# Two attention layers with routed experts, processed in two token chunks

A Trainium2 kernel in raw Bass, and a series of changes to it. Each change is traced through the code, then its result is given.

The kernel sends 32 token tiles through a first layer of cross-attention, MLP, routing to 64 experts and expert matmuls, and then through a second layer with 16 experts, in two chunks of 16 tiles. Each engine runs its own instruction stream, and counted semaphores order the streams; `Steps` orders dependent Vector instructions by a semaphore of their own. After routing, the Vector engine's `weights`, `slots` and `positions` turn a chunk's selection into weights, a slot table and row positions; Pool then scatters the rows to DRAM, and the experts work through 48 steps of four 128-row blocks per chunk. In a step the Tensor engine transposes and multiplies, the Scalar engine copies and applies Silu, the Vector engine forms `EH` and copies its transpose from bank 5 to `EHT`, and the sync queue loads and stores rows. Buffers such as `A1`, `RT5`, `AW` and the eight PSUM banks are reused by phase, so a wait has to cover the last reader of each region.

## The inputs

The reference program's inputs, by name, type and shape:

~~~text
x: float32 [32, 128, 128]
ctx_1024: float32 [32, 77, 128]
g_xattn: float32 [2]
g_ffn: float32 [2]
L0_xattn_wq: float32 [128, 1024]
L0_xattn_wk: float32 [128, 1024]
L0_xattn_wv: float32 [128, 1024]
L0_xattn_wo: float32 [1024, 128]
L0_xattn_bo: float32 [128]
L0_xattn_w1: float32 [128, 512]
L0_xattn_b1: float32 [512]
L0_xattn_w2: float32 [512, 128]
L0_xattn_b2: float32 [128]
L0_xattn_ln1_g: float32 [128]
L0_xattn_ln1_b: float32 [128]
L0_xattn_ln2_g: float32 [128]
L0_xattn_ln2_b: float32 [128]
L0_ffn_gate_w: float32 [64, 128]
L0_ffn_gate_bias: float32 [64]
L0_ffn_Wg: float32 [64, 88, 128]
L0_ffn_Wu: float32 [64, 88, 128]
L0_ffn_Wd: float32 [64, 128, 88]
L0_ffn_Sg: float32 [176, 128]
L0_ffn_Su: float32 [176, 128]
L0_ffn_Sd: float32 [128, 176]
L1_xattn_Wq: float32 [32, 128]
L1_xattn_bq: float32 [32]
L1_xattn_Wk: float32 [32, 128]
L1_xattn_bk: float32 [32]
L1_xattn_Wv: float32 [128, 128]
L1_xattn_bv: float32 [128]
L1_ffn_scale: float32 [128]
L1_ffn_gate_w: float32 [16, 128]
L1_ffn_gate_b: float32 [16]
L1_ffn_mlp1_w: float32 [16, 256, 128]
L1_ffn_mlp1_b: float32 [16, 256]
L1_ffn_mlp2_w: float32 [16, 128, 128]
L1_ffn_mlp2_b: float32 [16, 128]
~~~

## The kernel

This version passes the check below. Parts that the changes do not touch are left out, as marked.

~~~python
import math
from contextlib import ExitStack
import numpy as np
import concourse.bass as bass
from concourse import mybir
F32 = mybir.dt.float32
BF16 = mybir.dt.bfloat16
I32 = mybir.dt.int32
U32 = mybir.dt.uint32
ALU = mybir.AluOpType
ACT = mybir.ActivationFunctionType
AX_X = mybir.AxisListType.X
P = 128
D = 128
B = 32
NC_CTX = 77
H, DH = 16, 64
INNER = H * DH
MLP = 512
E, NG, EI = 64, 8, 88
TOPK, TOPG = 8, 4
E1, K1 = 16, 4
QK = 32
EPS = 1e-5
CHUNKS = 2
TC = B // CHUNKS
G = 4
GC = TC // G
SLOTS = TC * P * TOPK // P + E
SS = SLOTS // G
ROW = D + E
BIG = 65536.0
GONE = -1e30
LIMIT, ALPHA = 7.0, 1.702
V_LN1G, V_LN1B, V_LN2G, V_LN2B, V_B1, V_SCALE, V_BM1 = 0, 1, 2, 3, 4, 8, 9
V_BQ, V_BK, V_GATES, V_END = 25, 26, 27, 31
R_LN1G, R_LN1B, R_BO, R_B2, R_BV, R_GBIAS, R_GB1, R_END = 0, 128, 256, 384, 512, 640, 704, 720
C_ID, C_UP, C_STEP, C_SLOT, C_HOT = 0, 128, 256, 272, 274
class Steps:
    def __init__(self, sem, eng):
        self.sem, self.eng, self.base, self.k = sem, eng, 0, 0
    def done(self, ins):
        ins.then_inc(self.sem, 1)
        self.k += 1
    def wait(self):
        self.eng.wait_ge(self.sem, self.base + self.k)
    def step(self, ins):
        self.done(ins)
        self.wait()
    def loop(self, lo, hi, body, per):
        start = self.base + self.k
        with self.eng.Fori(lo, hi) as i:
            self.base, self.k = (i - lo) * per + start, 0
            body(i)
            assert self.k == per, self.k
        self.base, self.k = start + (hi - lo) * per, 0
def build(nc, a):
    one = lambda i: bass.ds(i, 1)
    ctx = ExitStack()
    with ctx:
        def sb(name, shape, dt=F32):
            return ctx.enter_context(nc.sbuf_tensor("sb_" + name, shape, dt))
        def sem(name):
            return ctx.enter_context(nc.semaphore(name))
        X = sb("X", [P, B, D])
        Yf = sb("Y", [P, B * D])
        Y = Yf[:, :].rearrange("p (b d) -> p b d", b=B)
        XR = sb("XR", [P, TC, ROW])
        WGU = sb("WGU", [P, E, 2 * EI])
        RW_ = sb("RW", [P, E * D])
        WD = RW_[0:EI, :].rearrange("p (e d) -> p e d", e=E)
        CTX = RW_[0:NC_CTX, 0:B * D].rearrange("p (b d) -> p b d", b=B)
        WVT = RW_[0:DH, B * D:B * D + H * D].rearrange("p (h d) -> p h d", h=H)
        WO = RW_[0:DH, B * D + H * D:B * D + 2 * H * D].rearrange("p (h d) -> p h d", h=H)
        AW = sb("AW", [P, 4096])
        WQ, WK = AW[:, 0:1024], AW[:, 1024:2048]
        WH = AW[:, 2048:4096].rearrange("p (h d) -> p h d", h=H)
# ... lines 78 to 81 left out
        VEC = sb("VEC", [P, V_END])
        ROWS = sb("ROWS", [P, R_END])
        CON = sb("CON", [P, C_HOT])
        TG = sb("TG", [P, 4])
        GWT = sb("GWT", [P, E])
        SGW = sb("SGW", [P, 4, EI])
        SDW = sb("SDW", [EI, 2, D])
        UPB = sb("UPB", [P, P], BF16)
        ONB = sb("ONB", [P, P], BF16)
        SELB = sb("SELB", [P, TC, E], BF16)
        CSB = sb("CSB", [P, TC, E], BF16)
        POS = sb("POS", [P, B * TOPK], U32)
        TE = sb("TE", [P, CHUNKS, 2], I32)
        TER = sb("TER", [1, CHUNKS * SLOTS], I32)
        ZT = sb("ZT", [P, G * D])
        BS = sb("BS", [P, TC, 6])
        BSC = sb("BSC", [P, TC, 6])
        ST = sb("ST", [P, 7, TC])
        BSX = sb("BSX", [P, TC, 6])
        STX = sb("STX", [P, 3, TC])
        STC = sb("STC", [NC_CTX, 2, TC])
        N2 = sb("N2", [P, 2 * H])
        RN = sb("RN", [P, 2 * H])
        NT = sb("NT", [P, 4, E])
        PAUSE = sb("PAUSE", [P, 1])
        PS = ctx.enter_context(nc.psum_tensor("PS", [P, 8, 512], F32))
        ID = CON[:, C_ID:C_ID + P]
        SQQ, SQK, QN, KN, QT, PB, GB = (A1[:, 1024 * i:1024 * (i + 1)] for i in range(7))
        ZC, VN = RT5[0:NC_CTX, 1024:1024 + D], RT5[0:NC_CTX, 1152:1152 + D]
        QNT, KNT = RT5[:, 1280:1280 + D], RT5[:, 1408:1408 + NC_CTX]
        ZERO = RT5[:, 0:ROW]
        HT = A1[:, 0:2048].rearrange("p (c n) -> p c n", c=4)
        XT = A1[:, 2048:2560]
        TMP = A1[:, 2560:3072]
        SIL = A1[0:EI, 3072:4096].rearrange("p (c n) -> p c n", c=2)
        SHH = A1[0:EI, 4096:5120].rearrange("p (c n) -> p c n", c=2)
        RS, RC, RA, RB, RK = (RT5[:, 1024 * i:1024 * (i + 1)] for i in range(5))
        XB = [A1[:, 768 * i:768 * (i + 1)].rearrange("p (t n) -> p t n", t=G) for i in range(4)]
        EXT = A1[:, 3072:3584]
        ESI = A1[:, 3584:3584 + G * EI].rearrange("p (t n) -> p t n", t=G)
        EH = A1[:, 4096:4096 + G * EI].rearrange("p (t n) -> p t n", t=G)
        EHT = [A1[0:EI, 4608 + 512 * i:5120 + 512 * i] for i in range(2)]
        YB = [A1[:, 5632 + 512 * i:6144 + 512 * i].rearrange("p (t n) -> p t n", t=G) for i in range(2)]
        W1E = RT5[:, 0:2048].rearrange("p (e n) -> p e n", e=E1)
        W2E = RT5[:, 2048:4096].rearrange("p (e n) -> p e n", e=E1)
        LW = RT5[:, 4096:5120]
        WQT, WKT, WVT1, GW1 = LW[:, 0:32], LW[:, 32:64], LW[:, 64:192], LW[:, 192:208]
        B2S = LW[0:48, 208:336]
        HOT = XR[:, :, :].rearrange("p t n -> p (t n)")[:, 0:E1 * P // 2].bitcast(BF16)
        HOTF = AW[:, 0:2048]
        GBUF = [Yf[:, 1024 * i:1024 * (i + 1)] for i in range(4)]
        CG = AW[0:NC_CTX, 0:512].rearrange("p (t n) -> p t n", t=G)
        CT = AW[:, 512:512 + G * NC_CTX]
        KP = AW[0:QK, 1024:1024 + G * NC_CTX]
        VP = AW[0:NC_CTX, 1536:2048].rearrange("p (t n) -> p t n", t=G)
        QP = AW[0:QK, 2048:2560]
        ZS = AW[0:NC_CTX, 2560:3072]
        HM = [A1[:, 512 * i:512 * (i + 1)] for i in range(2)]
        SG = [A1[:, 1024 + 512 * i:1536 + 512 * i] for i in range(2)]
        XTL = A1[:, 2048:2560]
        SX = [A1[:, 3072 + 512 * i:3584 + 512 * i] for i in range(2)]
        AT = A1[:, 4096:4608]
        RED = A1[:, 6656:6656 + D]
        LB = WGU[:, :, :].rearrange("p e n -> p (e n)")
        TT, ZB = LB[:, 0:2048], LB[:, 2048:4096]
        RTF = LB[0:48, 4096:6144]
        RTB = LB[:, 6144:7168].bitcast(BF16)
        GL, GO = (LB[:, 7168 + 320 * i:7488 + 320 * i].rearrange("p (t e) -> p t e", t=TC) for i in range(2))
        GM8 = LB[:, 7808:7936].rearrange("p (t e) -> p t e", t=TC)
        GD, GSA, GSB, GSEL = (LB[:, 7936 + 256 * i:8192 + 256 * i] for i in range(4))
        R48 = LB[:, 8960:9728].rearrange("p (t j e) -> p t j e", t=TC, j=3)
        HIB = LB[:, 9728:9856].bitcast(BF16).rearrange("p (t e) -> p t e", t=TC)
        GSUM = LB[:, 9856:9856 + TC]
        xs = [nc.dram_tensor(f"sorted_rows{c}", [SLOTS * P, ROW], F32).ap() for c in range(CHUNKS)]
        ys = [nc.dram_tensor(f"sorted_out{c}", [SLOTS * P, D], F32).ap() for c in range(CHUNKS)]
        te_d = nc.dram_tensor("slot_experts", [CHUNKS, SLOTS], I32).ap()
# ... lines 158 to 189 left out
        def bank(n, k=1, p0=0, p1=P):
            return PS[p0:p1, n:n + k, :].rearrange("p a n -> p (a n)")
        gu_bank = [PS[:, 1 + 2 * u:3 + 2 * u, :].rearrange("p a (c n) -> p (a c) n", c=2) for u in range(2)]
        def chunk_tiles(c):
            return c * TC, (c + 1) * TC
# ... lines 195 to 198 left out
        NGR = B // G
        def t3(x, n=G):
            return x.rearrange("p (t e) -> p t e", t=n)
        def layer2_act(act):
            def attention(c):
                lo, hi = c * GC, (c + 1) * GC
                def projections(g):
                    act.wait_ge(n_t, g + 1)
                    nc.scalar.activation(XTL, bank(0), ACT.Copy).then_inc(n_te, 1)
                    act.wait_ge(n_ct, g + 1)
                    nc.scalar.activation(CT, bank(1)[:, 0:G * NC_CTX], ACT.Copy).then_inc(n_cte, 1)
                    act.wait_ge(n_q, g + 1)
                    nc.scalar.activation(QP, bank(2, 1, 0, QK), ACT.Identity,
# ... lines 212 to 224 left out
            def route(c):
                for i in range(GC):
                    act.wait_ge(n_t2, c * GC + i + 1)
                    nc.scalar.activation(TT[:, i * 512:(i + 1) * 512], bank(i), ACT.Identity,
                                         scale=VEC[:, V_SCALE:V_SCALE + 1]).then_inc(n_t2e, 1)
                act.wait_ge(n_d, c + 1)
                nc.scalar.activation(GSA, GD, ACT.Silu)
                nc.scalar.activation(GSB, GD, ACT.Silu, scale=-1.0).then_inc(n_de, 1)
                for i in range(GC):
                    act.wait_ge(n_rt, c * GC + i + 1)
                    nc.scalar.activation(RTF[:, i * 512:(i + 1) * 512], bank(i, 1, 0, 48), ACT.Copy)
                    nc.scalar.activation(RTB[0:48, i * 512:(i + 1) * 512], bank(i, 1, 0, 48), ACT.Copy).then_inc(n_rte, 1)
            def experts(c):
                lo, hi = c * GC, (c + 1) * GC
                def sums(g):
                    act.wait_ge(l_y, g * E1 + (E1 + 2))
                    nc.scalar.activation(AT, PS[:, one(g % 2 + 4), :].rearrange("p a n -> p (a n)"),
                                         ACT.Copy).then_inc(n_acce, 1)
                def group(g, first=False):
                    for e in range(E1):
                        act.wait_ge(l_hm, g * E1 + (e + 3))
                        act.wait_ge(l_sx, g * E1 + (e + 1))
                        nc.scalar.activation(SG[e % 2], HM[e % 2], ACT.Silu, scale=ALPHA).then_inc(l_sg, 1)
                        if e == 1 and not first:
                            sums(g - 1)
                group(lo, True)
                with act.Fori(lo + 1, hi) as g:
                    group(g)
                sums(hi - 1)
            act.sem_inc(l_sg, 2)
            for c in range(CHUNKS):
                attention(c)
                route(c)
                experts(c)
        def layer2_dve(dve, S, bn, tile_stats, gathered):
            v = nc.vector
            mean, rstd, both, t1, t2 = (ST[:, i, :] for i in range(5))
            sh = [P, TC, D]
            def attention(c):
                lo, hi = c * GC, (c + 1) * GC
                def z(g):
                    for t in range(G):
                        i = (g - lo) * G + t
                        ins = v.tensor_scalar(ZT[:, t * D:(t + 1) * D], X[:, g * G + t, :], mean[:, one(i)],
                                              rstd[:, one(i)], ALU.subtract, ALU.mult)
                    ins.then_inc(n_z, 1)
# ... lines 271 to 278 left out
                def x(g):
                    dve.wait_ge(n_o, g + 1)
                    tiles = bass.ds(g * G, G)
                    v.scalar_tensor_tensor(X[:, tiles, :], t3(bank(6)), TG[:, 2:3], X[:, tiles, :], ALU.mult,
                                           ALU.add).then_inc(n_x, 1)
                    dve.wait_ge(n_x, g + 1)
                    bn(X, BS, ([(g - lo) * G + t for t in range(G)], [g * G + t for t in range(G)]))
# ... lines 286 to 288 left out
                z(lo + 1)
                def body(g):
                    sigmoid(g)
                    dve.wait_ge(n_t, g + 2)
                    z(g + 2)
                    x(g)
                    values(g + 1)
# ... lines 296 to 303 left out
            def route(c):
                lo, hi = c * GC, (c + 1) * GC
                def z(g):
                    for t in range(G):
                        i = (g - lo) * G + t
                        ins = v.tensor_scalar(t3(ZB, TC)[:, i, :], X[:, g * G + t, :], mean[:, one(i)],
                                              both[:, one(i)], ALU.subtract, ALU.mult)
                    ins.then_inc(n_z2, 1)
# ... lines 312 to 318 left out
                dve.wait_ge(n_z2, hi)
                S.wait()
                xc = X[:, c * TC:(c + 1) * TC, :]
                S.step(v.tensor_tensor(xc, xc, t1.unsqueeze(2).to_broadcast(sh), ALU.mult))
# ... lines 323 to 350 left out
            def experts(c):
                lo, hi = c * GC, (c + 1) * GC
                def x(g):
                    dve.wait_ge(n_f, g + 1)
                    tiles = bass.ds(g * G, G)
                    v.scalar_tensor_tensor(X[:, tiles, :], t3(bank(7)), TG[:, 3:4], X[:, tiles, :], ALU.mult, ALU.add).then_inc(l_fin, 1)
                def group(g, first=False):
                    for e in range(E1 + 2):
                        if e < E1:
                            dve.wait_ge(l_h, g * E1 + (e + 1))
                            dve.wait_ge(l_sg, g * E1 + (e + 1))
                            v.tensor_scalar(HM[e % 2], bank(e % 2), VEC[:, V_BM1 + e:V_BM1 + e + 1], LIMIT,
                                            ALU.add, ALU.min).then_inc(l_hm, 1)
                        if e >= 2:
                            k = e - 2
                            dve.wait_ge(l_sg, g * E1 + (k + 3))
                            dve.wait_ge(l_bc, g * E1 + (k + 1))
                            dve.wait_ge(l_y, g * E1 + (k + 1))
                            v.scalar_tensor_tensor(SX[k % 2], SG[k % 2], (LIMIT + 1.0) / ALPHA, bank(2 + k % 2),
                                                   ALU.mult, ALU.mult).then_inc(l_sx, 1)
                        if e == 5 and not first:
                            x(g - 1)
                        if c + 1 < CHUNKS and e >= 6 and e % 3 == 0 and e < 18:
                            r = e // 3 - 2
                            gathered(g * 4 + (TC + r), r, (c + 1) * TC)
                gathers = 2 * G if c + 1 < CHUNKS else 0
                group(lo, True)
                S.loop(lo + 1, hi, group, gathers)
                if gathers:
                    tile_stats(slice(0, TC))
                x(hi - 1)
            dve.wait_ge(ld_hot, 16)
            v.tensor_copy(HOT, HOTF).then_inc(l_dve, 1)
            dve.wait_ge(ld_l, 16 * 7)
            dve.sem_inc(l_hm, 2)
            dve.sem_inc(l_sx, 2)
            for i in range(2):
                dve.wait_ge(e_st[i], 16 * (SS // 2) * CHUNKS)
            S.done(v.memset(RTB, 0.0))
            S.done(v.memset(GL[:, :, E1:E1 + 4], GONE))
# ... lines 391 to 394 left out
        def layer2_pe(pe):
            mm = nc.tensor.matmul
            def attention(c):
                lo, hi = c * GC, (c + 1) * GC
                def projections(g, first=False):
# ... lines 400 to 408 left out
                    pe.wait_ge(n_te, g + 1)
                    mm(bank(2, 1, 0, QK), WQT, XTL, start=True, stop=True).then_inc(n_q, 1)
                    pe.wait_ge(n_cte, g + 1)
                    mm(bank(3, 1, 0, QK)[:, 0:G * NC_CTX], WKT, CT, start=True, stop=True)
# ... lines 413 to 456 left out
            def experts(c):
                lo, hi = c * GC, (c + 1) * GC
                def acc(g):
                    return PS[:, one(g % 2 + 4), :].rearrange("p a n -> p (a n)")
                def cols(x, g):
                    return x[:, bass.ds((g - lo) * 512, 512)]
                def sums(g):
                    pe.wait_ge(n_acce, g + 1)
                    for t in range(G):
                        ins = nc.tensor.transpose(PS[:, 7, t * P:(t + 1) * P], AT[:, t * P:(t + 1) * P], ID)
                    ins.then_inc(n_f, 1)
                def group(g, first=False):
                    for e in range(E1 + 3):
                        if e < E1:
                            pe.wait_ge(l_hm, g * E1 + (e + 1))
                            mm(bank(e % 2), W1E[:, e, :], cols(TT, g), start=True, stop=True).then_inc(l_h, 1)
                        if e == 0:
                            mm(acc(g), B2S, cols(RTF, g), start=True, stop=False)
                        if 2 <= e < E1 + 2:
                            k = e - 2
                            pe.wait_ge(l_sx, g * E1 + (k + 1))
                            mm(bank(2 + k % 2), HOT[:, k * P:(k + 1) * P], cols(RTB, g), start=True,
                               stop=True).then_inc(l_bc, 1)
                        if e >= 3:
                            k = e - 3
                            pe.wait_ge(l_sx, g * E1 + (k + 3))
                            mm(acc(g), W2E[:, k, :], SX[k % 2], start=False, stop=(k == E1 - 1)).then_inc(l_y, 1)
                        if e == 2 and not first:
                            sums(g - 1)
                pe.wait_ge(n_rte, hi)
                group(lo, True)
                with pe.Fori(lo + 1, hi) as g:
                    group(g)
                sums(hi - 1)
            pe.wait_ge(ld_l, 16 * 7)
            pe.wait_ge(l_dve, 1)
            pe.sem_inc(l_y, 2)
# ... lines 494 to 498 left out
        def _(sp):
            for dst, name in ((CON, "con"), (VEC, "vec"), (ROWS, "rows")):
                sp.dma_start(dst[:], a[name]).then_inc(ld_c, 16)
            sp.dma_start(X[:, 0:TC, :], a["x"][:, 0:TC, :]).then_inc(ld_x[0], 16)
            sp.dma_start(CTX[:, 0:TC, :], a["ctx"][:, 0:TC, :]).then_inc(ld_x[0], 16)
# ... lines 504 to 521 left out
            sp.wait_ge(a_y, B + 1)
            sp.dma_start(WD, a["wd"]).then_inc(ld_wd, 16)
            def rows_of(t, step):
                return t[bass.ds(step * (G * P), G * P), :].rearrange("(p t) n -> p t n", p=P)
            for c in range(CHUNKS):
                o = c * SS
                for i in range(2):
                    sp.wait_ge(p_sc[i], 16 * TOPK * (TC // 2) * (c + 1))
                def load(i, r):
                    sp.dma_start(XB[r][:, :, :], rows_of(xs[c], i)).then_inc(e_ld[r], 16)
                def store(i, r):
                    sp.wait_ge(e_ye, o + i + 1)
                    sp.dma_start(rows_of(ys[c], i), YB[r % 2][:, :, :]).then_inc(e_st[r % 2], 16)
                if c == 0:
                    sp.wait_ge(r_x, B // G)
                for i in range(4):
                    if c:
                        sp.wait_ge(e_h, o - 4 + i + 2)
                    load(i, i)
                with sp.Fori(0, SS // 4 - 1) as q:
                    for r in range(4):
                        sp.wait_ge(e_h, q * 4 + (o + r + 2))
                        load(q * 4 + (r + 4), r)
                        store(q * 4 + r, r)
                for r in range(4):
                    store(SS - 4 + r, r)
            sp.wait_ge(l_dve, 1)
            sp.dma_start(CG[:, :, :], a["ctx"][:, 0:G, :]).then_inc(l_cg, 16)
# ... lines 550 to 559 left out
        def _(pool):
            def rows(c):
                if c:
                    for i in range(2):
                        pool.wait_ge(p_sc[i], 16 * TOPK * (TC // 2) * c)
                with pool.Fori(c * GC, (c + 1) * GC) as g:
                    pool.wait_ge(r_z, g + 1)
                    dst = XR[:, bass.ds(g * G - c * TC, G), 0:D]
                    nc.gpsimd.tensor_copy(dst, ZT[:, :].rearrange("p (t d) -> p t d", t=G)).then_inc(r_zc, 1)
            def scatter(c):
                pool.wait_ge(t_rw, c + 1)
                pool.wait_ge(r_zc, (c + 1) * GC)
                pool.wait_ge(zeroed, 16 * CHUNKS)
# ... lines 573 to 586 left out
            def gather(c):
                lo, hi = chunk_tiles(c)
                for i in range(2):
                    pool.wait_ge(e_st[i], 16 * (SS // 2) * (c + 1))
                for b in range(lo, hi):
                    r = b % 4
# ... lines 593 to 605 left out
        def _(act):
            S = Steps(astep, act)
            act.wait_ge(ld_c, 48)
            nc.scalar.activation(TG[:], VEC[:, V_GATES:V_GATES + 4], ACT.Tanh).then_inc(gates, 1)
            for i in range(4):
                act.wait_ge(wh_mm, i + 1)
                nc.scalar.activation(AW[:, 2048 + 512 * i:2560 + 512 * i], bank(1 + i), ACT.Copy).then_inc(wh_ok, 1)
            def attention(c):
                lo, hi = chunk_tiles(c)
# ... lines 615 to 627 left out
                def roots(b, j):
                    act.wait_ge(a_n2, b * 2 + (1 + j))
                    h = slice(j * H, (j + 1) * H)
                    nc.scalar.activation(RN[:, h], N2[:, h], ACT.Sqrt).then_inc(a_rt, 1)
                def out2(ready, done, dst, b):
                    act.wait_ge(ready, b + 1)
                    nc.scalar.activation(dst, bank(5, 2), ACT.Copy).then_inc(done, 1)
                def g_out(b, j):
                    act.wait_ge(a_g, b * 2 + (1 + j))
                    nc.scalar.activation(GB[:, 512 * j:512 * (j + 1)], bank(5 + j), ACT.Copy).then_inc(a_ge, 1)
                qk_in(lo)
                q_sq(lo)
# ... lines 640 to 672 left out
            def route(c):
                lo, hi = c * GC, (c + 1) * GC
                def z_out(g):
                    act.wait_ge(r_t, g + 1)
                    nc.scalar.activation(XT, bank(0), ACT.Copy).then_inc(r_te, 1)
                def silus(g):
                    for n in range(2):
                        act.wait_ge(r_gu, g * 2 + (n + 1))
                        nc.scalar.activation(SIL[:, n, :], bank(1 + 2 * n, 1, 0, EI), ACT.Silu).then_inc(r_si, 1)
                z_out(lo)
                silus(lo)
# ... lines 684 to 688 left out
                act.wait_ge(t_rank, c + 1)
                nc.scalar.activation(RA, bank(5, 2), ACT.Copy)
                nc.scalar.activation(NT[:, 1, :], bank(7)[:, 0:E], ACT.Copy).then_inc(t_rout, 1)
            def experts(c):
                o = c * SS
                def x_out(i):
                    act.wait_ge(e_t, o + i + 1)
                    nc.scalar.activation(EXT, bank(0), ACT.Copy).then_inc(e_te, 1)
                def silu(i, u):
                    act.wait_ge(e_gu, o + i + 1)
                    act.wait_ge(e_h, o + i + 1)
                    nc.scalar.activation(ESI, gu_bank[u][:, :, 0:EI], ACT.Silu).then_inc(e_si, 1)
                def y_out(i, u, first=False):
                    act.wait_ge(e_y, o + i + 1)
                    if not first:
                        act.wait_ge(e_st[u], i * 8 + (16 * (o // 2) - 8 * u))
                    nc.scalar.activation(YB[u][:, :, :].rearrange("p t n -> p (t n)"), bank(6 + u),
                                         ACT.Copy).then_inc(e_ye, 1)
                x_out(0)
                silu(0, 0)
                x_out(1)
                silu(1, 1)
                x_out(2)
                def body(i, r, first=False):
                    x_out(i + 2)
                    silu(i + 1, (r + 1) % 2)
                    y_out(i - 1, (r - 1) % 2, first)
                body(1, 1, c == 0)
                body(2, 2, c == 0)
                if c == 0:
                    act.wait_ge(t_rw, CHUNKS)
                    for dst, name in ((W1E, "w1e"), (W2E, "w2e"), (WQT, "wqT1"), (WKT, "wkT1"), (WVT1, "wvT1"),
                                      (GW1, "gw1"), (B2S, "b2s")):
                        act.dma_start(dst, a[name]).then_inc(ld_l, 16)
                    act.dma_start(HOTF, a["hot"]).then_inc(ld_hot, 16)
                with act.Fori(0, (SS - 8) // 4) as q:
                    for r in range(4):
                        body(q * 4 + (3 + r), 3 + r)
                i = 3 + (SS - 8)
                while i + 2 < SS:
                    body(i, i % 4)
                    i += 1
                silu(SS - 1, 1)
                y_out(SS - 3, 1)
                y_out(SS - 2, 0)
                y_out(SS - 1, 1)
            for c in range(CHUNKS):
                attention(c)
                mlp(c)
                route(c)
            for c in range(CHUNKS):
# ... lines 740 to 742 left out
        def _(dve):
            v = nc.vector
            S = Steps(dstep, dve)
# ... lines 746 to 754 left out
            dve.wait_ge(gates, 1)
            def rsqrt(dst, src, tmp):
                S.step(v.tensor_scalar(tmp.bitcast(I32), src.bitcast(I32), 1, None, ALU.logical_shift_right))
                S.step(v.tensor_scalar(dst.bitcast(I32), tmp.bitcast(I32), -1, 0x5F3759DF, ALU.mult, ALU.add))
# ... lines 759 to 762 left out
            def norms(stats, mean, inv, work, twice=False):
# ... lines 764 to 775 left out
                rsqrt(inv[:, 0:n], w[:, 0:n], t[:, 0:n])
            def bn(src, dst, places):
                v.memset(PAUSE[:], 0.0)
                for i, j in zip(*places):
                    ins = v.bn_stats(dst[:, i, :], src[:, j, :])
                S.done(ins)
            mean, rstd = ST[:, 0, :], ST[:, 1, :]
            k = slice(0, NC_CTX)
            def tile_stats(tiles, rms=False):
                S.wait()
                norms(BS[:, tiles, :], mean[:, tiles], ST[:, 1:3, tiles], ST[:, 3:7, tiles], rms)
            def first_stats():
                def four(q):
                    for j in range(G):
                        v.bn_stats(BSX[:, q * G + j, :], X[:, q * G + j, :])
                        ins = v.bn_stats(BSC[k, q * G + j, :], CTX[:, q * G + j, :])
                    S.done(ins)
                S.loop(0, TC // G, four, 1)
            def attention_stats():
                S.wait()
                norms(BSX, STX[:, 0, :], STX[:, 1:3, :], ST[:, 3:7, :], True)
                norms(BSC[k], STC[:, 0, :], STC[:, 1:2, :], ST[k, 3:7, :])
            def attention(c):
# ... lines 799 to 801 left out
                def z(b):
                    i = b - lo
                    v.tensor_scalar(ZT[:, 0:D], X[:, b, :], meanx[:, one(i)], bothx[:, one(i)], ALU.subtract, ALU.mult)
                    v.tensor_scalar(ZC, CTX[:, b, :], meanc[:, one(i)], rstdc[:, one(i)],
                                    ALU.subtract, ALU.mult).then_inc(a_z, 1)
                def next_z(b):
                    dve.wait_ge(a_t, b)
                    z(b)
# ... lines 810 to 817 left out
                def vn(b):
                    i = b - lo
                    S.step(v.tensor_scalar(VN, CTX[:, b, :], meanc[:, one(i)], rstdc[:, one(i)],
                                           ALU.subtract, ALU.mult))
                    S.step(v.tensor_tensor(VN, VN, ROWS[k, R_LN1G:R_LN1G + D], ALU.mult))
                    v.tensor_tensor(VN, VN, ROWS[k, R_LN1B:R_LN1B + D], ALU.add).then_inc(a_vn, 1)
                def normalise(b, j, n, squares, src, dst, done):
                    h = slice(j * H, (j + 1) * H)
                    dve.wait_ge(a_sq, b * 2 + (1 + j))
                    v.tensor_reduce(N2[0:n, h], squares.rearrange("p (h d) -> p h d", h=H), AX_X,
                                    ALU.add).then_inc(a_n2, 1)
                    dve.wait_ge(a_rt, b * 2 + (1 + j))
                    S.step(v.tensor_scalar(RN[0:n, h], RN[0:n, h], 1e-12, None, ALU.max))
                    S.step(v.reciprocal(RN[0:n, h], RN[0:n, h]))
                    v.tensor_tensor(dst.rearrange("p (h d) -> p h d", h=H), src.rearrange("p (h d) -> p h d", h=H),
                                    RN[0:n, h].unsqueeze(2).to_broadcast([n, H, DH]), ALU.mult).then_inc(done, 1)
                def queries(b):
                    normalise(b, 0, P, SQQ, bank(1, 2), QN, a_qn)
                def keys(b):
                    normalise(b, 1, NC_CTX, SQK[k, :], bank(3, 2, 0, NC_CTX), KN[k, :], a_kn)
                def y(b):
                    dve.wait_ge(a_o, b + 1)
                    v.tensor_tensor(Y[:, b, :], bank(7)[:, 0:D], Y[:, b, :], ALU.add).then_inc(a_y, 1)
                    dve.wait_ge(a_y, b + 2)
                    bn(Y, BS, ([b - lo], [b]))
                z(lo)
                vn(lo)
                if c:
                    weights()
                    slots(c - 1)
                    positions(c - 1)
                queries(lo)
                keys(lo)
                next_z(lo + 1)
                def body(b, last=False):
                    if not last:
                        next_z(b + 2)
                    if c + 1 < CHUNKS:
                        next_stats(b)
                    residual(b)
                    queries(b + 1)
                    dve.wait_ge(a_p, b + 1)
                    vn(b + 1)
                    keys(b + 1)
                    if last:
                        residual(b + 1)
                        if c:
                            dve.wait_ge(r_z, c * GC)
                        tile_stats(slice(0, TC - 2))
                    y(b)
                if c + 1 < CHUNKS:
                    dve.wait_ge(ld_x[c + 1], 32)
                S.loop(lo, hi - 2, body, 10 if c + 1 < CHUNKS else 9)
                body(hi - 2, True)
                if c + 1 < CHUNKS:
                    next_stats(hi - 1)
                y(hi - 1)
            def mlp(c):
                lo, hi = c * GC, (c + 1) * GC
                def z(g):
                    for t in range(G):
                        i = (g - lo) * G + t
                        ins = v.tensor_scalar(ZT[:, t * D:(t + 1) * D], Y[:, g * G + t, :], mean[:, one(i)],
                                              rstd[:, one(i)], ALU.subtract, ALU.mult)
                    ins.then_inc(m_z, 1)
# ... lines 883 to 897 left out
                if c + 1 < CHUNKS:
                    attention_stats()
                def body(g):
                    dve.wait_ge(m_t, g + 2)
                    z(g + 2)
                    x(g)
# ... lines 904 to 908 left out
            def route(c):
                lo, hi = c * GC, (c + 1) * GC
                if c:
                    for i in range(2):
                        dve.wait_ge(p_sc[i], 16 * TOPK * (TC // 2) * c)
                else:
                    dve.wait_ge(zeroed, 16 * CHUNKS)
                def z(g):
                    for t in range(G):
                        i = (g - lo) * G + t
                        ins = v.tensor_scalar(ZT[:, t * D:(t + 1) * D], X[:, g * G + t, :], mean[:, one(i)],
                                              rstd[:, one(i)], ALU.subtract, ALU.mult)
                    ins.then_inc(r_z, 1)
                def rest(g):
# ... lines 923 to 925 left out
                    for n in range(2):
                        dve.wait_ge(r_si, g * 2 + (n + 1))
                        v.tensor_tensor(SHH[:, n, :], SIL[:, n, :], bank(2 + 2 * n, 1, 0, EI), ALU.mult).then_inc(r_h, 1)
                    dve.wait_ge(r_o, g + 1)
                    v.scalar_tensor_tensor(X[:, bass.ds(g * G, G), :], bank(5).rearrange("p (t d) -> p t d", t=G),
# ... lines 931 to 941 left out
            def choose(c):
                t3 = lambda x, n=TC: x.rearrange("p (t e) -> p t e", t=n)
                C = t3(RC)
# ... lines 945 to 948 left out
                N = TC * NG
# ... lines 950 to 980 left out
                A = t3(RA)
# ... lines 982 to 990 left out
                for t in range(1, TC):
                    S.wait()
                    ins = v.tensor_tensor(CSB[:, t, :], CSB[:, t - 1, :], SELB[:, t - 1, :], ALU.add)
                    if t < TC - 1:
                        S.done(ins)
                ins.then_inc(t_sel, 1)
            t16 = lambda x: x.rearrange("p (t e) -> p t e", t=TC)
            def weights():
                S.step(v.tensor_copy(t16(RB), SELB[:, :, :]))
                S.step(v.tensor_tensor(RS, RS, RB, ALU.mult))
                sm = RK[:, 512:512 + TC]
                S.step(v.tensor_reduce(sm, t16(RS), AX_X, ALU.add))
                S.step(v.tensor_scalar(sm, sm, 1e-20, None, ALU.add))
                S.step(v.reciprocal(sm, sm))
                S.step(v.tensor_scalar(sm, sm, 2.5, None, ALU.mult))
                S.done(v.tensor_tensor(XR[:, :, D:ROW], t16(RS), sm.unsqueeze(2).to_broadcast([P, TC, E]), ALU.mult))
            def slots(c):
                dve.wait_ge(t_rout, c + 1)
                S.wait()
                nt, end, base = NT[:, 0, :], NT[:, 1, :], NT[:, 2, :]
                sh = [P, E, TC]
                big = RS.rearrange("p (e j) -> p e j", e=E)
                S.step(v.tensor_tensor(big, end.unsqueeze(2).to_broadcast(sh),
                                       CON[:, C_STEP:C_STEP + TC].unsqueeze(1).to_broadcast(sh), ALU.is_gt))
                S.step(v.tensor_reduce(nt, big, AX_X, ALU.add))
                S.step(v.tensor_tensor_scan(end, NT[:, 3, :], nt, 0.0, ALU.mult, ALU.add))
                S.step(v.tensor_tensor(base, end, nt, ALU.subtract))
                S.step(v.tensor_scalar(base, base, float(P), None, ALU.mult))
                n = SLOTS // 2
                for j in range(2):
                    w = RS[0:n, 64 * j:64 * j + 64]
                    S.done(v.tensor_scalar(w, end[0:n], CON[0:n, C_SLOT + j:C_SLOT + j + 1], None, ALU.is_le))
                S.wait()
                S.step(v.tensor_reduce(NT[0:n, 0, 0:2], RS[0:n, 0:128].rearrange("p (j e) -> p j e", j=2), AX_X, ALU.add))
                v.tensor_scalar(TE[0:n, c, :], NT[0:n, 0, 0:2], E - 1.0, None, ALU.min).then_inc(t_te, 1)
            def positions(c):
                base = NT[:, 2, :]
                m8 = t16(RK[:, 0:TC * 8])
                S.step(v.tensor_tensor(t16(RA), t16(RA),
                                       base.unsqueeze(1).to_broadcast([P, TC, E]), ALU.add))
                S.step(v.tensor_scalar(RA, RA, -1.0, BIG, ALU.mult, ALU.add))
                S.step(v.tensor_tensor(RA, RA, RB, ALU.mult))
                for t in range(TC):
                    ins = v.max(m8[:, t, :], t16(RA)[:, t, :])
                S.step(ins)
                pos = POS[:, c * TC * TOPK:(c + 1) * TC * TOPK]
                slot, r4 = (RS[:, 128 * i:128 * (i + 1)].bitcast(U32) for i in range(2))
                S.step(v.tensor_scalar(pos, RK[:, 0:TC * 8], -1.0, BIG, ALU.mult, ALU.add))
                S.done(v.tensor_scalar(slot, pos, 7, G - 1, ALU.logical_shift_right, ALU.bitwise_and))
                S.step(v.tensor_scalar(r4, pos, P - 1, 2, ALU.bitwise_and, ALU.logical_shift_left))
                S.step(v.tensor_tensor(slot, slot, r4, ALU.bitwise_or))
                S.step(v.tensor_scalar(pos, pos, 9, 9, ALU.logical_shift_right, ALU.logical_shift_left))
                v.tensor_tensor(pos, pos, slot, ALU.bitwise_or).then_inc(t_rw, 1)
                dve.wait_ge(t_rw, c + 1)
            def gathered(b, r, lo):
                dve.wait_ge(l_g[r], (b - r) * (4 * TOPK) + 16 * TOPK)
                S.step(v.tensor_reduce(RED, GBUF[r].rearrange("p (k d) -> p d k", k=TOPK), AX_X, ALU.add))
                v.scalar_tensor_tensor(X[:, b, :], RED, TG[:, 1:2], X[:, b, :], ALU.mult, ALU.add).then_inc(l_red, 1)
                dve.wait_ge(l_red, b + 1)
                bn(X, BS, ([b - lo], [b]))
            def experts(c):
                o = c * SS
                dve.wait_ge(t_ter, 16 * (c + 1))
                def h(i, r):
                    e = slot_experts(dve, c, i)
                    dve.wait_ge(e_si, o + i + 1)
                    dve.wait_ge(e_ht, o + i + 1)
                    for t in range(G):
                        ins = v.scalar_tensor_tensor(EH[:, t, :], ESI[:, t, :], XB[r][:, t, one(e[t] + D)],
                                                     gu_bank[r % 2][:, t, EI:2 * EI], ALU.mult, ALU.mult)
                    ins.then_inc(e_h, 1)
                def hT_out(i, r):
                    dve.wait_ge(e_ht, o + i + 2)
                    v.tensor_copy(EHT[r % 2], bank(5, 1, 0, EI)).then_inc(e_hte, 1)
                h(0, 0)
                def body(i, r):
                    hT_out(i, r)
                    h(i + 1, (r + 1) % 4)
                done = 0
                if not c:
                    last = CHUNKS - 1
                    done = 4
                    body(0, 0)
                    weights()
                    body(1, 1)
                    slots(last)
                    body(2, 2)
                    positions(last)
                    body(3, 3)
                else:
                    done = GC * 8
                    start = (c - 1) * TC
                    def steps8(q):
                        for r in range(8):
                            body(q * 8 + r, r % 4)
                            if r % 2:
                                gathered(q * 4 + (start + r // 2), r // 2, start)
                    S.loop(0, GC, steps8, 8)
                with dve.Fori(done // 4, SS // 4 - 1) as q:
                    for r in range(4):
                        body(q * 4 + r, r)
                if c:
                    tile_stats(slice(0, TC))
                for i in range(SS - 4, SS - 1):
                    body(i, i % 4)
                hT_out(SS - 1, 3)
            first_stats()
            attention_stats()
            for c in range(CHUNKS):
                attention(c)
                mlp(c)
                route(c)
            dve.sem_inc(e_h, 1)
            for c in range(CHUNKS):
                experts(c)
            layer2_dve(dve, S, bn, tile_stats, gathered)
        @block.tensor
        def _(pe):
            mm = nc.tensor.matmul
            pe.wait_ge(ld_c, 48)
            pe.wait_ge(ld_w, 64)
            for i in range(4):
# ... lines 1113 to 1234 left out
            def experts(c):
                o = c * SS
                pe.wait_ge(t_ter, 16 * (c + 1))
                def T(i, r):
                    pe.wait_ge(e_ld[r], i * 4 + (4 * o + 16 - 4 * r))
                    for t in range(G):
                        ins = nc.tensor.transpose(PS[:, 0, t * P:(t + 1) * P], XB[r][:, t, 0:D], ID)
                    ins.then_inc(e_t, 1)
                def gu(i, r):
                    e = slot_experts(pe, c, i)
                    pe.wait_ge(e_te, o + i + 1)
                    for t in range(G):
                        ins = mm(gu_bank[r % 2][:, t, 0:2 * EI], EXT[:, t * P:(t + 1) * P], WGU[:, e[t], :],
                                 start=True, stop=True)
                    ins.then_inc(e_gu, 1)
                def hT(i):
                    pe.wait_ge(e_h, o + i + 2)
                    for t in range(G):
                        ins = nc.tensor.transpose(PS[0:EI, 5, t * P:(t + 1) * P], EH[:, t, :], ID)
                    ins.then_inc(e_ht, 1)
                def down(i, u):
                    e = slot_experts(pe, c, i)
                    pe.wait_ge(e_hte, o + i + 1)
                    if not isinstance(i, int) or i + o >= 2:
                        pe.wait_ge(e_ye, o + i - 1)
                    for t in range(G):
                        ins = mm(PS[:, 6 + u, t * D:(t + 1) * D], EHT[u][:, t * P:(t + 1) * P], WD[:, e[t], :],
                                 start=True, stop=True)
                    ins.then_inc(e_y, 1)
                T(0, 0)
                gu(0, 0)
                T(1, 1)
                gu(1, 1)
                hT(0)
                T(2, 2)
                def body(i, r):
                    gu(i + 1, (r + 1) % 4)
                    T(i + 2, (r + 2) % 4)
                    hT(i)
                    down(i - 1, (r - 1) % 2)
                body(1, 1)
                body(2, 2)
                with pe.Fori(0, (SS - 8) // 4) as q:
                    for r in range(4):
                        body(q * 4 + (3 + r), (3 + r) % 4)
                i = 3 + (SS - 8)
                while i + 2 < SS:
                    body(i, i % 4)
                    i += 1
                gu(SS - 1, 3)
                hT(SS - 2)
                down(SS - 3, 1)
                hT(SS - 1)
                down(SS - 2, 0)
                down(SS - 1, 1)
# ... lines 1290 to 1305 left out
_OUT = "out"
def kernel(**inputs):
# ... lines 1308 to 1360 left out
    a = {k: nc.dram_tensor("in_" + k, v.shape, mybir.dt.from_np(v.dtype), kind="ExternalInput").ap()
         for k, v in arrays.items()}
    a[_OUT] = nc.dram_tensor(_OUT, (P, B, D), F32, kind="ExternalOutput").ap()
# ... lines 1364 to 1367 left out
~~~

## The check

Each version is built for the chip and then run in the instruction-level simulator with its race detector on. The run must end, and the outputs must be finite and agree with the reference within bounds. A version can fail by a data race (a PSUM bank conflict among them), a semaphore race, a deadlock, NaN or inf, wrong values, a read of memory that it has not written, or a refusal by the build. The simulator fills memory that was never written with NaN and refuses most reads of bytes that still belong to an earlier tile.

## Change 1, to the kernel above

~~~diff
--- before.py
+++ after.py
@@ -842,10 +842,6 @@
                     bn(Y, BS, ([b - lo], [b]))
                 z(lo)
                 vn(lo)
-                if c:
-                    weights()
-                    slots(c - 1)
-                    positions(c - 1)
                 queries(lo)
                 keys(lo)
                 next_z(lo + 1)
~~~

The change removes the calls of `weights`, `slots` and `positions` that the Vector engine makes near the start of `attention` for the second chunk. Two things are to be checked: whether `t_rw` and `t_te` reach every count that is waited for, and whether the first chunk's selection in `RS`, `RA` and `SELB` is used before `route` for the next chunk overwrites it.

`slots` ends by raising `t_te` and `positions` by raising `t_rw`, each once per call. The calls that remain are `slots(last)` and `positions(last)` in the Vector engine's `experts(0)`, with `last` equal to 1, so each semaphore gets one increment where two chunks need two. Pool's `scatter(0)` waits with `pool.wait_ge(t_rw, c + 1)` for 1. On the Vector queue `attention`, `mlp` and `route` of both chunks come before any `experts`.

Chunk 0's selection loses its readers: `weights` took `SELB` and `RS`, `positions` took `RA`. The remaining calls are made for chunk 1, so no table for chunk 0 would ever be formed.

The queue stops before that matters. `route(1)` opens with `dve.wait_ge(p_sc[i], 16 * TOPK * (TC // 2) * c)`, which is 1024, the count of chunk 0's scatter. That scatter waits for `t_rw` at 1. The only increment left is in `experts(0)`, behind `route(1)` on the waiting Vector queue. The circle is closed, and `r_z` never passes 4 for the other engines.

Verdict: it deadlocks.

Result: the version deadlocked.

~~~text
DeadlockException: Deadlock detected!
simulate(): machine quiescent with 44 timeline(s) still parked — deadlock:
  core 0 I-12318: parked on DeviceAcquire { device: Engine { engine: Activation, component: WAIT_STAGE }, role: OTHER, parts: DeviceParts { mask: 65535, mode: 0 } }
  core 0 I-2237: parked on SemWait { wait: SyncWait { sync_type: semaphore, id: 145, ant_name: Some("rt_zT"), wait_mode: sem_ge_imm, wait_value: Some(5), wait_reg: None }, receive_overhead_ns: 8 }
  core 0 I-2239: parked on DeviceAcquire { device: Engine { engine: Activation, component: WAIT_STAGE }, role: OTHER, parts: DeviceParts { mask: 65535, mode: 0 } }
  core 0 I-2241: parked on DeviceAcquire { device: Engine { engine: Activation, component: WAIT_STAGE }, role: OTHER, parts: DeviceParts { mask: 65535, mode: 0 } }
[cut]
~~~

## Change 2, to the kernel above

~~~diff
--- before.py
+++ after.py
@@ -256,7 +256,7 @@
                 attention(c)
                 route(c)
                 experts(c)
-        def layer2_dve(dve, S, bn, tile_stats, gathered):
+        def layer2_dve(dve, S, bn, tile_stats, add_rows, add_to_x):
             v = nc.vector
             mean, rstd, both, t1, t2 = (ST[:, i, :] for i in range(5))
             sh = [P, TC, D]
@@ -370,9 +370,12 @@
                                                    ALU.mult, ALU.mult).then_inc(l_sx, 1)
                         if e == 5 and not first:
                             x(g - 1)
-                        if c + 1 < CHUNKS and e >= 6 and e % 3 == 0 and e < 18:
+                        if c + 1 < CHUNKS and e >= 6 and e < 18:
                             r = e // 3 - 2
-                            gathered(g * 4 + (TC + r), r, (c + 1) * TC)
+                            if e % 3 == 0:
+                                add_rows(g * 4 + (TC + r), r)
+                            if e % 3 == 1:
+                                add_to_x(g * 4 + (TC + r), (c + 1) * TC)
                 gathers = 2 * G if c + 1 < CHUNKS else 0
                 group(lo, True)
                 S.loop(lo + 1, hi, group, gathers)
@@ -698,6 +701,9 @@
                     act.wait_ge(e_gu, o + i + 1)
                     act.wait_ge(e_h, o + i + 1)
                     nc.scalar.activation(ESI, gu_bank[u][:, :, 0:EI], ACT.Silu).then_inc(e_si, 1)
+                def hT_out(i, u):
+                    act.wait_ge(e_ht, o + i + 2)
+                    nc.scalar.activation(EHT[u], bank(5, 1, 0, EI), ACT.Copy).then_inc(e_hte, 1)
                 def y_out(i, u, first=False):
                     act.wait_ge(e_y, o + i + 1)
                     if not first:
@@ -709,9 +715,11 @@
                 x_out(1)
                 silu(1, 1)
                 x_out(2)
+                hT_out(0, 0)
                 def body(i, r, first=False):
                     x_out(i + 2)
                     silu(i + 1, (r + 1) % 2)
+                    hT_out(i, r % 2)
                     y_out(i - 1, (r - 1) % 2, first)
                 body(1, 1, c == 0)
                 body(2, 2, c == 0)
@@ -729,7 +737,9 @@
                     body(i, i % 4)
                     i += 1
                 silu(SS - 1, 1)
+                hT_out(SS - 2, 0)
                 y_out(SS - 3, 1)
+                hT_out(SS - 1, 1)
                 y_out(SS - 2, 0)
                 y_out(SS - 1, 1)
             for c in range(CHUNKS):
@@ -1042,9 +1052,11 @@
                 S.step(v.tensor_scalar(pos, pos, 9, 9, ALU.logical_shift_right, ALU.logical_shift_left))
                 v.tensor_tensor(pos, pos, slot, ALU.bitwise_or).then_inc(t_rw, 1)
                 dve.wait_ge(t_rw, c + 1)
-            def gathered(b, r, lo):
+            def add_rows(b, r):
                 dve.wait_ge(l_g[r], (b - r) * (4 * TOPK) + 16 * TOPK)
-                S.step(v.tensor_reduce(RED, GBUF[r].rearrange("p (k d) -> p d k", k=TOPK), AX_X, ALU.add))
+                S.done(v.tensor_reduce(RED, GBUF[r].rearrange("p (k d) -> p d k", k=TOPK), AX_X, ALU.add))
+            def add_to_x(b, lo):
+                S.wait()
                 v.scalar_tensor_tensor(X[:, b, :], RED, TG[:, 1:2], X[:, b, :], ALU.mult, ALU.add).then_inc(l_red, 1)
                 dve.wait_ge(l_red, b + 1)
                 bn(X, BS, ([b - lo], [b]))
@@ -1059,12 +1071,8 @@
                         ins = v.scalar_tensor_tensor(EH[:, t, :], ESI[:, t, :], XB[r][:, t, one(e[t] + D)],
                                                      gu_bank[r % 2][:, t, EI:2 * EI], ALU.mult, ALU.mult)
                     ins.then_inc(e_h, 1)
-                def hT_out(i, r):
-                    dve.wait_ge(e_ht, o + i + 2)
-                    v.tensor_copy(EHT[r % 2], bank(5, 1, 0, EI)).then_inc(e_hte, 1)
                 h(0, 0)
                 def body(i, r):
-                    hT_out(i, r)
                     h(i + 1, (r + 1) % 4)
                 done = 0
                 if not c:
@@ -1083,8 +1091,11 @@
                     def steps8(q):
                         for r in range(8):
                             body(q * 8 + r, r % 4)
+                            b = q * 4 + (start + r // 2)
                             if r % 2:
-                                gathered(q * 4 + (start + r // 2), r // 2, start)
+                                add_to_x(b, start)
+                            else:
+                                add_rows(b, r // 2)
                     S.loop(0, GC, steps8, 8)
                 with dve.Fori(done // 4, SS // 4 - 1) as q:
                     for r in range(4):
@@ -1093,7 +1104,6 @@
                     tile_stats(slice(0, TC))
                 for i in range(SS - 4, SS - 1):
                     body(i, i % 4)
-                hT_out(SS - 1, 3)
             first_stats()
             attention_stats()
             for c in range(CHUNKS):
@@ -1103,7 +1113,7 @@
             dve.sem_inc(e_h, 1)
             for c in range(CHUNKS):
                 experts(c)
-            layer2_dve(dve, S, bn, tile_stats, gathered)
+            layer2_dve(dve, S, bn, tile_stats, add_rows, add_to_x)
         @block.tensor
         def _(pe):
             mm = nc.tensor.matmul
~~~

The change moves `hT_out` from the Vector engine to the Scalar engine and splits `gathered` into `add_rows` and `add_to_x`, called at separate points. Two things are to be checked: whether `add_to_x` reads `RED` only after the reduction for the same tile has completed, and whether `hT_out` has finished reading bank 5 before the next `hT` writes it.

`add_rows` registers its reduction into `RED` with `S.done`, and `add_to_x` begins with `S.wait()`, whose count includes it. In `steps8` an even `r` reduces tile `b` and the next odd `r` adds the same `b`; in layer two the pairs are `e` 6 and 7, 9 and 10, 12 and 13, 15 and 16. The next reduction follows `dve.wait_ge(l_red, b + 1)`, so `RED` has been read by then. Each loop still counts 8 steps.

For bank 5, `hT(i)` waits only for `e_h` at `o + i + 2`, which is `h(i)`. The Vector `body` now holds `h(i + 1, ...)` alone, so `e_h` at that count says nothing about the copy of step `i - 1`. Take step 1. `h(1)` waits for `e_si` at 2, raised by `silu(1, 1)`, and for `e_ht` at 2, raised by `hT(0)`. On the Scalar queue `silu(1, 1)` and `x_out(2)` both precede `hT_out(0, 0)`. The Tensor queue passes `gu(2, ...)` on `x_out(2)` and reaches `hT(1)` with `e_h` at 3.

No wait on `e_hte` comes before it, since the first `down` follows `hT(1)`. The transpose writes bank 5 while the Scalar engine can still be reading step 0 from it.

Verdict: it fails with a data race.

Result: the version failed with a data race.

~~~text
PsumBankConflict: PSUM bank conflict (core 0): PE WRITE(PS) and the earlier Activation READ(PS) both use PSUM bank 5, partitions 0-31, and nothing orders them: the earlier instruction is Activation instruction #401 and engine PE is only synchronized with Activation instructions through #400. Two engines may not access one 2048-byte PSUM bank within the same 32-partition quadrant at the same time, reads included and whether or not their bytes overlap (here partitions 0-87 on Activation and 0-87 on PE): the bank is one single-ported RAM per partition and the hardware does not arbitrate. On trn2 the NEFF runs to completion and NRT reports TRAINIUM_NC_ERROR_TYPE_PSUM_COLLISION (NRT_EXEC_COMPLETED_WITH_ERR, code 1004), a colliding read can return corrupted data and a colliding Activation or DVE write is mostly dropped; measured for every pairing of a PE write, an Activation read or write and a DVE read or write in one block, clean across quadrants and across banks. Order the two with a semaphore wait, or put them on different banks. (neuron-cc's scheduler fences such pairs, in a pass concourse does not run; Tile serializes the accesses to each PSUM bank.)
[cut]
~~~

## Change 3, to the kernel above

~~~diff
--- before.py
+++ after.py
@@ -525,6 +525,12 @@
                 return t[bass.ds(step * (G * P), G * P), :].rearrange("(p t) n -> p t n", p=P)
             for c in range(CHUNKS):
                 o = c * SS
+                if c == CHUNKS - 1:
+                    sp.wait_ge(t_rw, CHUNKS)
+                    for dst, name in ((W1E, "w1e"), (W2E, "w2e"), (WQT, "wqT1"), (WKT, "wkT1"), (WVT1, "wvT1"),
+                                      (GW1, "gw1"), (B2S, "b2s")):
+                        sp.dma_start(dst, a[name]).then_inc(ld_l, 16)
+                    sp.dma_start(HOTF, a["hot"]).then_inc(ld_hot, 16)
                 for i in range(2):
                     sp.wait_ge(p_sc[i], 16 * TOPK * (TC // 2) * (c + 1))
                 def load(i, r):
@@ -715,12 +721,6 @@
                     y_out(i - 1, (r - 1) % 2, first)
                 body(1, 1, c == 0)
                 body(2, 2, c == 0)
-                if c == 0:
-                    act.wait_ge(t_rw, CHUNKS)
-                    for dst, name in ((W1E, "w1e"), (W2E, "w2e"), (WQT, "wqT1"), (WKT, "wkT1"), (WVT1, "wvT1"),
-                                      (GW1, "gw1"), (B2S, "b2s")):
-                        act.dma_start(dst, a[name]).then_inc(ld_l, 16)
-                    act.dma_start(HOTF, a["hot"]).then_inc(ld_hot, 16)
                 with act.Fori(0, (SS - 8) // 4) as q:
                     for r in range(4):
                         body(q * 4 + (3 + r), 3 + r)
@@ -842,10 +842,6 @@
                     bn(Y, BS, ([b - lo], [b]))
                 z(lo)
                 vn(lo)
-                if c:
-                    weights()
-                    slots(c - 1)
-                    positions(c - 1)
                 queries(lo)
                 keys(lo)
                 next_z(lo + 1)
@@ -867,7 +863,16 @@
                     y(b)
                 if c + 1 < CHUNKS:
                     dve.wait_ge(ld_x[c + 1], 32)
-                S.loop(lo, hi - 2, body, 10 if c + 1 < CHUNKS else 9)
+                start = lo
+                if c:
+                    body(lo)
+                    weights()
+                    body(lo + 1)
+                    slots(c - 1)
+                    body(lo + 2)
+                    positions(c - 1)
+                    start = lo + 3
+                S.loop(start, hi - 2, body, 10 if c + 1 < CHUNKS else 9)
                 body(hi - 2, True)
                 if c + 1 < CHUNKS:
                     next_stats(hi - 1)
~~~

The change moves the layer-two weight loads from the Scalar queue to the sync queue before the last chunk, and spreads `weights`, `slots` and `positions` between the first bodies of the second chunk's `attention`. Two things are to be checked: whether `RS`, `RA`, `RB` and `RK` keep their values across those bodies, and whether the loads overwrite `RT5` and `AW` only after their last use.

`RS`, `RA`, `RB` and `RK` are columns 0, 2048, 3072 and 4096 of `RT5`, 1024 wide each. Attention's pieces of `RT5` are `ZC`, `VN`, `QNT` and `KNT`, columns 1024 to 1484, all inside `RC`, which none of the three functions reads. A body therefore leaves the four intact. The order stays `weights`, `slots`, `positions`: `weights` consumes `RS` before `slots` overwrites it, and its `RB` survives for `positions`. Bodies 16, 17 and 18 are unrolled and the loop takes 19 to 29, so none is lost. `t_rw` reaches 1 before `route(1)` waits for chunk 0's scatter.

The loads wait for `t_rw` at `CHUNKS`, 2, raised by the last `tensor_tensor` of `positions(last)`, which is the final use of `RS` to `RK`. By then the Vector engine has passed `y(31)`, which waits for `a_o` at 32, so attention has finished with `WQ`, `WK` and its pieces of `RT5`. Expert steps use `A1`, `WGU` and `WD`, none of them in `RT5` or `AW`.

The sync queue issues the loads once: seven increments of 16 make `ld_l` 112, and one makes `ld_hot` 16. `positions(last)` needs nothing queued behind that wait.

Verdict: it passes the check.

Result: the version passed the check.

## Change 4, to the kernel above

~~~diff
--- before.py
+++ after.py
@@ -1093,7 +1093,6 @@
                     tile_stats(slice(0, TC))
                 for i in range(SS - 4, SS - 1):
                     body(i, i % 4)
-                hT_out(SS - 1, 3)
             first_stats()
             attention_stats()
             for c in range(CHUNKS):
~~~

The change removes the call `hT_out(SS - 1, 3)` that ends the Vector engine's `experts`. Two things are to be checked: whether `EHT[1]` holds the last step's transposed rows when `down(SS - 1, 1)` reads it, and whether `e_hte` reaches every count that `down` waits for in both chunks.

`EHT[1]` takes odd steps. The Vector engine's chunk 0 runs bodies 0 to 3, then 4 to 43 in the loop, then 44, 45 and 46, and `body(i, r)` copies step `i`. That makes 47 copies; the last one into `EHT[1]` is step 45. Nothing copies step 47, so the buffer would hold old rows for `down(SS - 1, 1)`.

That read does not happen. `down` for step 47 waits with `pe.wait_ge(e_hte, o + i + 1)` for 48, and `e_hte` stands at 47. Without it `e_y` stays at 47, and the Scalar engine's `y_out(SS - 1, 1)` waits for 48. Behind that call on the Scalar queue stands chunk 1's `silu(0, 0)`, which would raise `e_si` to 49.

The Vector engine has moved on to chunk 1, where `h(0, 0)` waits for `e_si` at `o + i + 1`, 49. The next `hT_out`, which would supply the missing count, stands behind `h(0, 0)`. Tensor waits for Vector, Vector for Scalar and Scalar for Tensor, already at the end of the first chunk.

Verdict: it deadlocks.

Result: the version deadlocked.

~~~text
DeadlockException: Deadlock detected!
simulate(): machine quiescent with 5 timeline(s) still parked — deadlock:
  Core 0: ACT waits for PE, PE waits for DVE, DVE waits for ACT.
  The program has branches, so an instruction said to be still to come may never run.
  Core 0: ACT is stuck at I-2408 (EventSemaphore, just before kernel.py:705): ex_y (Sem176) is 47 and must be >= 48. PE I-9794 (Matmult, kernel.py:1260) would add 1, but comes 8 instructions after I-9766, where PE is stuck; 12 more instructions would add to it.
  Core 0: PE is stuck at I-9766 (EventSemaphore, just before kernel.py:1260): ex_hT_out (Sem175) is 47 and must be >= 48. DVE I-5563 (TensorCopy, kernel.py:1064) would add 1, but comes 12 instructions after I-5524, where DVE is stuck; 14 more instructions would add to it.
[cut]
~~~

## Change 5, to the kernel above

~~~diff
--- before.py
+++ after.py
@@ -256,7 +256,7 @@
                 attention(c)
                 route(c)
                 experts(c)
-        def layer2_dve(dve, S, bn, tile_stats, gathered):
+        def layer2_dve(dve, S, bn, tile_stats, add_rows, add_to_x):
             v = nc.vector
             mean, rstd, both, t1, t2 = (ST[:, i, :] for i in range(5))
             sh = [P, TC, D]
@@ -370,9 +370,12 @@
                                                    ALU.mult, ALU.mult).then_inc(l_sx, 1)
                         if e == 5 and not first:
                             x(g - 1)
-                        if c + 1 < CHUNKS and e >= 6 and e % 3 == 0 and e < 18:
+                        if c + 1 < CHUNKS and e >= 6 and e < 18:
                             r = e // 3 - 2
-                            gathered(g * 4 + (TC + r), r, (c + 1) * TC)
+                            if e % 3 == 0:
+                                add_rows(g * 4 + (TC + r), r)
+                            if e % 3 == 1:
+                                add_to_x(g * 4 + (TC + r), (c + 1) * TC)
                 gathers = 2 * G if c + 1 < CHUNKS else 0
                 group(lo, True)
                 S.loop(lo + 1, hi, group, gathers)
@@ -698,6 +701,9 @@
                     act.wait_ge(e_gu, o + i + 1)
                     act.wait_ge(e_h, o + i + 1)
                     nc.scalar.activation(ESI, gu_bank[u][:, :, 0:EI], ACT.Silu).then_inc(e_si, 1)
+                def hT_out(i, u):
+                    act.wait_ge(e_ht, o + i + 2)
+                    nc.scalar.activation(EHT[u], bank(5, 1, 0, EI), ACT.Copy).then_inc(e_hte, 1)
                 def y_out(i, u, first=False):
                     act.wait_ge(e_y, o + i + 1)
                     if not first:
@@ -709,9 +715,11 @@
                 x_out(1)
                 silu(1, 1)
                 x_out(2)
+                hT_out(0, 0)
                 def body(i, r, first=False):
                     x_out(i + 2)
                     silu(i + 1, (r + 1) % 2)
+                    hT_out(i, r % 2)
                     y_out(i - 1, (r - 1) % 2, first)
                 body(1, 1, c == 0)
                 body(2, 2, c == 0)
@@ -729,7 +737,9 @@
                     body(i, i % 4)
                     i += 1
                 silu(SS - 1, 1)
+                hT_out(SS - 2, 0)
                 y_out(SS - 3, 1)
+                hT_out(SS - 1, 1)
                 y_out(SS - 2, 0)
                 y_out(SS - 1, 1)
             for c in range(CHUNKS):
@@ -1042,9 +1052,11 @@
                 S.step(v.tensor_scalar(pos, pos, 9, 9, ALU.logical_shift_right, ALU.logical_shift_left))
                 v.tensor_tensor(pos, pos, slot, ALU.bitwise_or).then_inc(t_rw, 1)
                 dve.wait_ge(t_rw, c + 1)
-            def gathered(b, r, lo):
+            def add_rows(b, r):
                 dve.wait_ge(l_g[r], (b - r) * (4 * TOPK) + 16 * TOPK)
-                S.step(v.tensor_reduce(RED, GBUF[r].rearrange("p (k d) -> p d k", k=TOPK), AX_X, ALU.add))
+                S.done(v.tensor_reduce(RED, GBUF[r].rearrange("p (k d) -> p d k", k=TOPK), AX_X, ALU.add))
+            def add_to_x(b, lo):
+                S.wait()
                 v.scalar_tensor_tensor(X[:, b, :], RED, TG[:, 1:2], X[:, b, :], ALU.mult, ALU.add).then_inc(l_red, 1)
                 dve.wait_ge(l_red, b + 1)
                 bn(X, BS, ([b - lo], [b]))
@@ -1059,12 +1071,8 @@
                         ins = v.scalar_tensor_tensor(EH[:, t, :], ESI[:, t, :], XB[r][:, t, one(e[t] + D)],
                                                      gu_bank[r % 2][:, t, EI:2 * EI], ALU.mult, ALU.mult)
                     ins.then_inc(e_h, 1)
-                def hT_out(i, r):
-                    dve.wait_ge(e_ht, o + i + 2)
-                    v.tensor_copy(EHT[r % 2], bank(5, 1, 0, EI)).then_inc(e_hte, 1)
                 h(0, 0)
                 def body(i, r):
-                    hT_out(i, r)
                     h(i + 1, (r + 1) % 4)
                 done = 0
                 if not c:
@@ -1083,8 +1091,11 @@
                     def steps8(q):
                         for r in range(8):
                             body(q * 8 + r, r % 4)
+                            b = q * 4 + (start + r // 2)
                             if r % 2:
-                                gathered(q * 4 + (start + r // 2), r // 2, start)
+                                add_to_x(b, start)
+                            else:
+                                add_rows(b, r // 2)
                     S.loop(0, GC, steps8, 8)
                 with dve.Fori(done // 4, SS // 4 - 1) as q:
                     for r in range(4):
@@ -1093,7 +1104,6 @@
                     tile_stats(slice(0, TC))
                 for i in range(SS - 4, SS - 1):
                     body(i, i % 4)
-                hT_out(SS - 1, 3)
             first_stats()
             attention_stats()
             for c in range(CHUNKS):
@@ -1103,7 +1113,7 @@
             dve.sem_inc(e_h, 1)
             for c in range(CHUNKS):
                 experts(c)
-            layer2_dve(dve, S, bn, tile_stats, gathered)
+            layer2_dve(dve, S, bn, tile_stats, add_rows, add_to_x)
         @block.tensor
         def _(pe):
             mm = nc.tensor.matmul
@@ -1249,6 +1259,8 @@
                     ins.then_inc(e_gu, 1)
                 def hT(i):
                     pe.wait_ge(e_h, o + i + 2)
+                    if not isinstance(i, int) or i + o >= 1:
+                        pe.wait_ge(e_hte, o + i)
                     for t in range(G):
                         ins = nc.tensor.transpose(PS[0:EI, 5, t * P:(t + 1) * P], EH[:, t, :], ID)
                     ins.then_inc(e_ht, 1)
~~~

The change moves `hT_out` to the Scalar engine, splits `gathered` into `add_rows` and `add_to_x`, and makes `hT` wait on `e_hte`. Two things are to be checked: whether the wait `pe.wait_ge(e_hte, o + i)` orders each read of bank 5 before the next `hT` and can always be met, and whether `add_to_x` reads `RED` only after its own tile's reduction has completed.

The Scalar engine calls `hT_out` for step 0, for 1 and 2, for 3 to 42 in its loop, for 43 to 45, then for 46 and 47: 48 increments of `e_hte` per chunk, in step order. So `pe.wait_ge(e_hte, o + i)` before `hT(i)` means that copy `i - 1` has left bank 5. The copy in turn waits for `e_ht` from its own `hT`. Ahead of copy `i - 1` the Scalar queue needs `down(i - 3)` and an older store for `y_out(i - 3)`, `T(i + 1)`, `gu(i)` and `h(i - 1)`, then `hT(i - 1)`; the Tensor queue issues its four before `hT(i)`, so the wait can be met. Step 0 of chunk 0 skips it, and chunk 1 starts at 48. `EHT[i % 2]` is safe because `hT(i)` follows `down(i - 2)`, and the Trainium skill's page on TensorE has matmuls complete in program order.

`add_rows` counts its reduction with `S.done`, and `add_to_x` for the same tile first runs `S.wait()` on that count. The pairs are `r` 0 and 1 up to 6 and 7 in `steps8`, and `e` 6 and 7 up to 15 and 16 in layer two. Each pair passes `dve.wait_ge(l_red, b + 1)`, so `RED` is read before its next write, and both loops keep 8 steps.

Verdict: it passes the check.

Result: the version passed the check.
